# A change to a kernel

A Trainium2 kernel in raw Bass. Each change is traced through the code before it is run; then its result is given, and at the end why.

## The inputs

From the reference program:

~~~python
kernel_name = 'mk_prb_d2_jaxref_r8_95a273'
~~~

The reference program's inputs, by name, type and shape:

~~~text
L0_attn_x: float32 [2, 1024, 256]
L0_attn_W_rvk: float32 [768, 256]
L0_attn_W_out: float32 [256, 256]
L0_attn_time_decay: float32 [256]
L0_attn_time_first: float32 [256]
L0_ffn_Wr: float32 [256, 4]
L0_ffn_br: float32 [4]
L0_ffn_Wg: float32 [4, 256, 1024]
L0_ffn_Wu: float32 [4, 256, 1024]
L0_ffn_Wd: float32 [4, 1024, 256]
L1_attn_block_values: float32 [128, 64, 64, 16]
L1_attn_cols: int32 [128]
L1_attn_rows: int32 [128]
L1_ffn_weight: float32 [256, 256]
L1_ffn_rram_variation: float32 [256, 256]
~~~

## The kernel

This version passes the check below. Parts that the changes do not touch are left out, as marked.

~~~python
from contextlib import ExitStack
import numpy as np
import concourse.bass as bass
from concourse import mybir
F32 = mybir.dt.float32
I32 = mybir.dt.int32
F32R = mybir.dt.float32r
ALU = mybir.AluOpType
ACT = mybir.ActivationFunctionType
AX = mybir.AxisListType
ds = bass.ds
P = 128
BATCH, SEQ, C = 2, 1024, 256
NT = BATCH * SEQ // P
KC = C // P
NE, FF = 4, 1024
# ... lines 17 to 19 left out
QT = 512
ROUNDS = BATCH * SEQ // QT
# ... lines 22 to 31 stand in the diff
UNIT = 12
EXPS = 6
STATE = 5
RP = 6
def col_of(i):
    b, half, m = i // 8, (i % 8) // 4, i % 4
    return (2 * half + b) * QT + m * P
def build(nc, x, w_rvk, w_out, decay, first, w_r, b_r, w_g, w_u, w_d, blocks, cols, rows, w_t, rram, out):
    x_v = x.rearrange("(i p) c -> p i c", p=P)
    out_v = out.rearrange("(i p) c -> p i c", p=P)
    slots_x = nc.dram_tensor("slots_x", (LOADS * P, C), F32).ap()
    slots_y = nc.dram_tensor("slots_y", (MT * P, C), F32).ap()
    with ExitStack() as ctx:
        place = {}
        def sb(name, shape, dt=F32):
            place[name] = -(-nc.sbuf_base // 32) * 32
            return ctx.enter_context(nc.sbuf_tensor(name, shape, dt))
        def over(name, base, first_col, cols_):
            return nc.alloc_sbuf_tensor_at(name, [P, cols_], F32R, offset=place[base] + 4 * first_col)[:, :]
        def bank(name):
            return ctx.enter_context(nc.psum_tensor(name, [P, 512], F32))
        def sem(name):
            return ctx.enter_context(nc.semaphore(name))
# ... lines 55 to 59 left out
        kvr_loop = big[:, (NE - 1) * per_e:NE * per_e + per_r].rearrange("p (j c a t) -> p j c a t",
                                                                       j=ROUNDS - 1, c=KC, a=3)
        kvr0 = sb("kvr0", [P, 1, KC, 3, QT])
        at = 0
        def part(cols_):
            nonlocal at
            at += cols_
# ... lines 67 to 80 stand in the diff
        o0 = per_r + STATE * (QT + 1)
# ... lines 82 to 87 stand in the diff
        rr_sb = wk[:, o1 + 1024:o1 + 1536].rearrange("p (k c) -> p k c", k=KC)
        h = sb("h", [P, FF])
        th = sb("th", [P, 2, 512])
        h_t = sb("h_t", [P, KF, P])
# ... lines 92 to 98 stand in the diff
        wv = sb("wv", [P, KC])
        uv = sb("uv", [P, KC])
        carry = sb("carry", [P, KC, ROUNDS + 2, STATE])
# ... lines 102 to 105 left out
        before = th[:, 0, 0:P]
        after = h[:, 0:P]
        zero = h[:, P:P + C]
        iota = h_t[:, 0, :]
        iota_r = h_t[:, 1, :]
        ones = th[:, 0, P:2 * P]
# ... lines 112 to 114 left out
        rows_i = sb("rows_i", [P, NBLK], I32)
        cols_i = sb("cols_i", [P, NBLK], I32)
# ... lines 117 to 124 stand in the diff
        used_i = sb("used_i", [P, 1], I32)
        top_w = sb("top_w", [P, NT])
        stats = sb("stats", [P, NT, 6])
        mv = sb("mv", [P, NT, 2])
        ve = sb("ve", [P, NT])
        rstd = sb("rstd", [P, NT])
        nmr = sb("nmr", [P, NT])
        xq_r = over("xq_r", "big", yg_at, NT * C).rearrange("p (i c) -> p i c", i=NT)
        xqt_r = over("xqt_r", "tr", 0, NT * C).rearrange("p (k n) -> p k n", k=KC)
        wt_hi = over("wt_hi", "big", NE * per_e + o1 + 512, KC * C).rearrange("p (k c) -> p k c", k=KC)
        wt_lo = over("wt_lo", "th", 512, KC * C).rearrange("p (k c) -> p k c", k=KC)
        e2 = 2 * per_e
# ... lines 137 to 143 stand in the diff
        lg = b1[:, 0:64].rearrange("p (i e) -> p i e", e=NE)
        mx = b1[:, 64:80]
# ... lines 146 to 155 left out
        ps = b1[:, 444:508].rearrange("p (i e) -> p i e", e=NE)
        pos = b2[:, 0:16]
# ... lines 158 to 177 stand in the diff
        py = bank("py")
        pr = bank("pr")
# ... lines 180 to 186 stand in the diff
        s_we = [sem(f"s_we{n}") for n in range(NE)]
        s_wt = sem("s_wt")
# ... lines 189 to 208 left out
        s_gd = sem("s_gd")
# ... lines 210 to 213 left out
        s_ba = sem("s_ba")
# ... lines 215 to 226 left out
        s_rv = sem("s_rv")
        s_re = sem("s_re")
        s_wk = sem("s_wk")
# ... lines 230 to 233 left out
        s_l1 = sem("s_l1")
        s_gy = [sem(f"s_gy{n}") for n in range(4)]
        s_zz = sem("s_zz")
        s_at = sem("s_at")
        s_e = sem("s_e")
        s_a1 = sem("s_a1")
# ... lines 240 to 245 left out
        s_xq = sem("s_xq")
        s_xca = sem("s_xca")
# ... lines 248 to 276 stand in the diff
            def step(eng, ins):
                ins.then_inc(s, 1)
                count[0] += 1
                eng.wait_ge(s, count[0])
            return step
        E3_TILE = 9
        ROUND_TILES = 4
# ... lines 284 to 289 stand in the diff
                if s == MT:
                    return finish(s - 1)
                with eng.If(used > s):
                    tile_(s)
                    from_(s + 1)
                with eng.If(used < s + 1):
                    finish(s - 1)
            from_(MAYBE)
        def skip_counts(eng, pairs_):
            for s_, now, _ in pairs_:
# ... lines 300 to 322 stand in the diff
                sp.dma_start(x_in[:, 4 * n:4 * n + 4, :], x_v[:, 4 * n:4 * n + 4, :]).then_inc(s_x[n], 16)
            sp.dma_start(wrvk_sb[:, :, :], w_rvk.rearrange("(k p) c -> p k c", p=P)).then_inc(s_c, 16)
            sp.wait_ge(s_k, 1)
            sp.wait_ge(s_c, 16 * N_SMALL)
            sp.dma_start(slots_x.rearrange("(i p) c -> p i c", p=P),
# ... lines 328 to 338 left out
            def expert_here(e):
                sp.wait_ge(s_we[e], 48)
                sp.sem_inc(s_wt, 1)
            load_expert(0)
            sp.wait_ge(s_sc, 16 * NT)
            sp.dma_start(xs[:, :], slots_x[0:P, :]).then_inc(s_xs, 16)
            for n in range(RING):
                sp.dma_start(ring[:, n, :], blocks[n]).then_inc(s_bk[n], 16)
            full = NBLK // RING
            def refill(n, slot):
                sp.wait_ge(s_ba, n - RING + 2)
                sp.dma_start(ring[:, slot, :], blocks[ds(n, 1)].rearrange("a p w -> p (a w)"))\
                    .then_inc(s_bk[slot], 16)
# ... lines 352 to 357 left out
            sp.wait_ge(s_xs, 32)
# ... lines 359 to 361 left out
            sp.wait_ge(s_rv, RP * ROUNDS)
# ... lines 363 to 366 left out
            sp.wait_ge(s_wk, UNIT * KC * (ROUNDS - 1))
            load_expert(NE - 1)
            refills(E3_TURN, E3_TURN + 3)
            expert_here(NE - 1)
# ... lines 371 to 405 stand in the diff
                                    base=0, pattern=[[1, P]], channel_multiplier=-1))
            step(g, g.affine_select(out=after, in_=ones[:, :], compare_op=ALU.is_gt, fill=0.0,
                                    base=0, pattern=[[-1, P]], channel_multiplier=1))
            step(g, g.iota(iota, pattern=[[1, P]], base=0, channel_multiplier=0,
                           allow_small_or_imprecise_dtypes=True))
            step(g, g.iota(iota_r, pattern=[[-1, P]], base=P, channel_multiplier=0,
# ... lines 412 to 419 left out
            g.tensor_tensor(w_lo, wrvk_sb[:, :, :], w_hi.bitcast(F32), ALU.subtract).then_inc(s_wl, 1)
# ... lines 421 to 423 left out
            for i in range(NT):
                g.indirect_dma_start(out=slots_x, out_offset=bass.IndirectOffsetOnAxis(ap=pos_i[:, i:i + 1], axis=0),
# ... lines 426 to 439 stand in the diff
            for n in range(NBLK // RING * RING, NBLK):
                add_block(n, n % RING, n // RING + 1)
# ... lines 442 to 444 left out
            for i in range(NT):
                if i == 4:
                    g.memset(xc[:, :, :, 0:KS], 0.0).then_inc(s_zz, 1)
# ... lines 448 to 456 stand in the diff
            a.dma_start(br_sb[:, :], b_r.partition_broadcast(P)).then_inc(s_c, 16)
            a.dma_start(dec[:, :], decay).then_inc(s_c, 16)
            a.dma_start(uv[:, :], first).then_inc(s_c, 16)
            a.dma_start(rows_i[:, :], rows.partition_broadcast(P)).then_inc(s_c, 16)
            a.dma_start(cols_i[:, :], cols.partition_broadcast(P)).then_inc(s_c, 16)
            a.dma_start(rc_i[:, 0:1], rows.unsqueeze(1)).then_inc(s_c, 16)
            a.dma_start(rc_i[:, 1:2], cols.unsqueeze(1)).then_inc(s_c, 16)
            for m in range(4):
                a.wait_ge(s_ve, m + 1)
                a.activation(ve[:, 4 * m:4 * m + 4], ve[:, 4 * m:4 * m + 4], ACT.Sqrt).then_inc(s_sd, 1)
            a.wait_ge(s_c, 16 * N_SMALL)
            a.activation(wr_2[:, :, 0:NE], wr_sb[:, :, :], ACT.Copy).then_inc(s_wh, 1)
            a.activation(w_hi, wrvk_sb[:, :, :], ACT.Copy).then_inc(s_wh, 1)
# ... lines 470 to 474 left out
            for g in range(ROUNDS):
                a.wait_ge(s_lt, g + 1)
                a.activation(lg_t[:, 512 * g:512 * g + 512], four[g][0:2 * NE, :], ACT.Copy).then_inc(s_lc, 1)
            a.activation(wv[:, :], dec[:, :], ACT.Exp).then_inc(s_cu, 1)
            def piece(j, p, src):
                c, kind = p // 3, p % 3
                a.wait_ge(s_rv, RP * j + p + 1)
                dst = (kvr_loop[:, j - 1] if j else kvr0[:, 0])[:, c, kind, :]
                if kind == 2:
                    a.activation(dst, src[:, :], ACT.Tanh, scale=0.5).then_inc(s_re, 1)
                else:
                    a.activation(dst, src[:, :], ACT.Copy).then_inc(s_re, 1)
            def exps(n, c):
                a.wait_ge(s_wk, UNIT * n + 3)
# ... lines 489 to 532 left out
            for n in range(2):
                a.sem_inc(s_ys[n], 16)
# ... lines 535 to 547 left out
            def all_tiles(unit):
                tile(0, 0, unit((1, 1)), first_tile=True)
                tile(1, 1, stored=0)
                with a.Fori(0, ROUNDS - 1) as it:
                    for jj in range(ROUND_TILES):
                        u = (it * 2 + (2 + jj // 2), jj // 2) if jj % 2 == 0 else None
# ... lines 554 to 559 stand in the diff
            e9 = a.value_load(eid_i[0:1, E3_TILE:E3_TILE + 1], min_val=0, max_val=NE - 1)
            with a.If(e9 > NE - 2):
                exps(1, 1)
                scaled(1, 1)
                with a.Fori(1, ROUNDS) as j:
# ... lines 565 to 570 left out
            def finish(s):
# ... lines 572 to 574 left out
                if m:
                    skip_counts(a, [(s_th, 2 * s + 2, 2 * m), (s_xe, s + 2, m), (s_ht, 2 * s + 2, 2 * m),
                                    (s_ye, s + 1, m)])
                    for q in range(s + 1, MT):
                        a.sem_inc(s_ys[q % 2], 16)
            rest(a, lambda s: tile(s, s % 2, stored=(s - 1) // 2 * 16), finish)
            a.activation(ve[:, 0:1], ve[:, 0:1], ACT.Sqrt).then_inc(s_q0, 1)
            def root(m):
                a.wait_ge(s_v1, m + 1)
                a.activation(ve[:, 4 * m:4 * m + 4], ve[:, 4 * m:4 * m + 4], ACT.Sqrt).then_inc(s_q1, 1)
# ... lines 585 to 596 left out
            a.wait_ge(s_zz, 1)
            for m in range(4):
                root(m)
                a.wait_ge(s_nm, m + 1)
                for i in range(4 * m, 4 * m + 4):
# ... lines 602 to 628 stand in the diff
            for n in range(NT // 2):
                t.wait_ge(s_xn, 2 * n + 2)
                for tt in range(2):
                    for k in range(KC):
                        q = (tt * KC + k) * P
                        mm = t.transpose(eight[n][:, q:q + P], xn[:, 2 * n + tt, k * P:(k + 1) * P], ident[:, :])
                mm.then_inc(s_tp, 1)
            def piece(j, p, dst):
# ... lines 637 to 639 left out
                for n, (w, src, k) in enumerate(parts):
                    mm = t.matmul(dst[:, :], w[:, k, w0:w0 + P], src[:, k, j * QT:(j + 1) * QT],
                                  start=(n == 0), stop=(n == len(parts) - 1))
                mm.then_inc(s_rv, 1)
# ... lines 644 to 651 left out
            for g in range(ROUNDS):
                t.wait_ge(s_ta, 2 * g + 2)
                t.wait_ge(s_tv, 2 * g + 2)
                for n, (src, k) in enumerate((src, k) for src in (x_hi, x_lo) for k in range(KC)):
                    mm = t.matmul(four[g][0:2 * NE, :], wr_2[:, k, :], src[:, k, chunk_of[g] * QT:(chunk_of[g] + 1) * QT],
                                  start=(n == 0), stop=(n == 2 * KC - 1))
                mm.then_inc(s_lt, 1)
            t.wait_ge(s_wl, 2)
            pieces(0, 2)
            for g in range(ROUNDS):
                t.wait_ge(s_lc, g + 1)
                for i in range(4 * g, 4 * g + 4):
                    mm = t.matmul(pr[:, NE * i:NE * i + NE], lg_t[:, i * P:(i + 1) * P], fold[0:2 * NE, :],
                                  start=True, stop=True)
            mm.then_inc(s_lg, 1)
            pieces(2, 4)
            t.wait_ge(s_oh, 1)
            t.matmul(pr[:, 64:128], before[:, :], oh.rearrange("p i e -> p (i e)"), start=True, stop=True)
            t.matmul(pr[:, 128:192], ones[:, :], oh.rearrange("p i e -> p (i e)"), start=True, stop=True)\
                .then_inc(s_cn, 1)
            pieces(4, 9)
            t.wait_ge(s_fb, 1)
            t.matmul(pr[:, 0:P], first_b, before[:, :], start=True, stop=True).then_inc(s_gp, 1)
# ... lines 675 to 682 stand in the diff
                for dst, w_at in ((pg[f], 0), (pu[f], up_at)):
                    for k in range(KC):
                        mm = t.matmul(dst[:, :], xs_t[:, par, k, :],
                                      big[:, ds(e * per_e + (w_at + k * FF + 512 * f), 512)],
                                      start=(k == 0), stop=(k == KC - 1))
                mm.then_inc(s_gu, 1)
            def turn_h(s, f):
                t.wait_ge(s_h, 2 * s + f + 1)
                for k in range(4):
                    q = 4 * f + k
                    mm = t.transpose(pt[f][:, k * P:(k + 1) * P], h[:, q * P:(q + 1) * P], ident[:, :])
                mm.then_inc(s_tr, 1)
            def turn_slots(s):
                t.wait_ge(s_xs, 16 * (s + 1))
                for k in range(KC):
                    mm = t.transpose(pr[:, k * P:(k + 1) * P], xs[:, k * P:(k + 1) * P], ident[:, :])
                mm.then_inc(s_xt, 1)
            def down(s):
# ... lines 701 to 703 left out
                for k in range(KF):
                    mm = t.matmul(py[:, 0:C], h_t[:, k, :], big[:, ds(e * per_e + (down_at + k * C), C)],
                                  start=(k == 0), stop=(k == KF - 1))
                mm.then_inc(s_y, 1)
# ... lines 708 to 729 left out
            t.wait_ge(s_re, RP * ROUNDS - 3)
# ... lines 731 to 744 left out
            t.wait_ge(s_l1, 64)
            t.wait_ge(s_wk, UNIT * 2 * ROUNDS)
            def attend(i):
                t.matmul(eight[i // 2][:, C * (i % 2):C * (i % 2) + C], ident[:, :], x1[:, i, :],
                         start=True, stop=False)
                for k in range(KC):
                    mm = t.matmul(eight[i // 2][:, C * (i % 2):C * (i % 2) + C], tr[:, k, col_of(i):col_of(i) + P], wout_sb[:, k, :],
                                  start=False, stop=(k == KC - 1))
                mm.then_inc(s_at, 1)
# ... lines 754 to 758 left out
                attend(i)
            def dense(i):
# ... lines 761 to 825 stand in the diff
            v.wait_ge(s_k, N_CONST)
            for m in range(5):
                if m < 4:
                    own = range(4 * m, 4 * m + 4)
                    v.wait_ge(s_x[m], 16)
                    for i in own:
                        ins = v.bn_stats(stats[:, i, :], x_in[:, i, :])
                    step(v, ins)
                    for i in own:
                        ins = v.bn_aggr(mv[:, i, :], stats[:, i, :])
# ... lines 836 to 838 left out
                if m:
                    v.wait_ge(s_sd, m)
                    step(v, v.reciprocal(rstd[:, 4 * m - 4:4 * m], ve[:, 4 * m - 4:4 * m]))
                    for i in range(4 * m - 4, 4 * m):
                        v.tensor_scalar(xn[:, i, :], x_in[:, i, :], mv[:, i, 0:1], rstd[:, i:i + 1],
                                        ALU.subtract, ALU.mult).then_inc(s_xn, 1)
            step(v, v.tensor_tensor(fold[:, :], ident[:, 0:NE], ident[:, NE:2 * NE], ALU.add))
            for n in range(NT // 2):
                v.wait_ge(s_ta, n + 1)
                own = slice(col_of(2 * n), col_of(2 * n) + 2 * P)
# ... lines 849 to 862 left out
            for e in range(1, NE):
                ins = v.tensor_tensor(oh[:, :, e], eq[:, :, e], seen, ALU.is_gt)
# ... lines 865 to 867 left out
            ins.then_inc(s_oh, 1)
            v.wait_ge(s_cn, 1)
            total = pr[:, 128:192].rearrange("p (i e) -> p e i", e=NE)
            for e in range(NE):
                ins = v.tensor_tensor_scan(incl[:, e, :], ones[:, 0:NT], total[:, e, :], 0.0, ALU.mult, ALU.add)
# ... lines 873 to 882 left out
            step(v, v.tensor_tensor(ps, ps, t_beg.unsqueeze(1).to_broadcast([P, NT, NE]), ALU.add))
            step(v, v.tensor_tensor(ps, ps, oh, ALU.mult))
            step(v, v.tensor_reduce(pos, ps, AX.X, ALU.add))
            step(v, v.tensor_copy(pos_i[:, :], pos))
            step(v, v.tensor_copy(used_i[:, :], t_end[:, NE - 1:NE]))
            step(v, v.tensor_tensor(ecmp, tiles[:, :].unsqueeze(2).to_broadcast([P, LOADS, 3]),
# ... lines 889 to 901 stand in the diff
            v.tensor_scalar(first_b, ones[:, :], firstc, None, ALU.mult).then_inc(s_fb, 1)
            step(v, v.tensor_tensor(tmp, same, iota_r, ALU.mult))
            step(v, v.tensor_reduce(fidx, tmp, AX.X, ALU.max))
            step(v, v.tensor_scalar(fidx, fidx, -1.0, float(P), ALU.mult, ALU.add))
            step(v, v.tensor_scalar(same, iota, fidx, None, ALU.is_equal))
            v.wait_ge(s_el, 1)
            step(v, v.tensor_reduce(sums, ex, AX.X, ALU.add))
            step(v, v.reciprocal(top_w[:, :], sums))
            v.wait_ge(s_gp, 1)
            step(v, v.tensor_tensor(tmp, same, pr[:, 0:P], ALU.mult))
            step(v, v.tensor_reduce(gid, tmp, AX.X, ALU.add))
# ... lines 913 to 924 stand in the diff
            step(v, v.memset(carry[:, :, :, 1:STATE], 0.0))
            v.wait_ge(s_cu, 1)
            step(v, v.tensor_scalar(wv[:, :], wv[:, :], -1.0, None, ALU.mult))
            step(v, v.tensor_tensor(hs[:, 0, :], wv[:, :], uv[:, :], ALU.add))
            v.tensor_scalar(hs[:, 1, :], hs[:, 0, :], 0.0, None, ALU.min).then_inc(s_hs, 1)
            v.wait_ge(s_hs, 1)
            v.tensor_scalar(hs[:, 0, :], hs[:, 0, :], -1.0, 0.0, ALU.mult, ALU.min).then_inc(s_hs, 1)
# ... lines 932 to 1022 left out
            def sums_of(m):
# ... lines 1024 to 1030 left out
                v.wait_ge(s_a1, 4 * m + 4)
# ... lines 1032 to 1034 left out
                for i in own:
                    ins = v.bn_aggr(mv[:, i, :], stats[:, i, :])
                step(v, ins)
                v.tensor_scalar(ve[:, 4 * m:4 * m + 4], mv[:, 4 * m:4 * m + 4, 1], EPS, None, ALU.add).then_inc(s_v1, 1)
            def normalise(m):
                v.wait_ge(s_q1, m + 1)
                own = slice(4 * m, 4 * m + 4)
                step(v, v.reciprocal(rstd[:, own], ve[:, own]))
                v.scalar_tensor_tensor(out=nmr[:, own], in0=mv[:, own, 0], scalar=-1.0, in1=rstd[:, own],
                                       op0=ALU.mult, op1=ALU.mult).then_inc(s_nm, 1)
                for i in range(4 * m, 4 * m + 4):
                    b, r = i // 8, 2 * (i % 8)
                    v.tensor_scalar(xc[0:64, b, r, KS - 1:KS - 1 + C], x1[0:64, i, :], mv[0:64, i, 0:1],
                                    rstd[0:64, i:i + 1], ALU.subtract, ALU.mult).then_inc(s_ln, 1)
            for m in range(4):
                sums_of(m)
                if m == 0:
                    v.wait_ge(s_zz, 1)
                normalise(m)
            v.wait_ge(s_ln, NT)
            def quantise(b):
                v.wait_ge(s_lo, 8 * b + 8)
                for q in range(2):
                    rows_ = slice(64 * q, 64 * q + 64)
                    src = xc[rows_, b, q:NROW:2, KS - 1 - q:KS - 1 - q + C]
                    dst = xq_r[rows_, 8 * b:8 * b + 8, :]
                    step(v, v.tensor_scalar(dst, src, TH_X, None, ALU.is_gt))
# ... lines 1062 to 1134 stand in the diff
        "w_out": a["L0_attn_W_out"].T,
        "decay": chunks(a["L0_attn_time_decay"]),
        "first": chunks(a["L0_attn_time_first"]),
        "w_r": a["L0_ffn_Wr"],
        "b_r": a["L0_ffn_br"],
# ... lines 1140 to 1146 stand in the diff
        "rram": a["L1_ffn_rram_variation"].T,
    }
# ... lines 1149 to 1156 left out
~~~

## The check

Each version is built for the chip and then run in the instruction-level simulator with its race detector on. The run must end, and the outputs must be finite and agree with the reference within bounds. A version can fail by a data race, a semaphore race, a deadlock, NaN or inf, wrong values, a read of memory that it has not written, or a refusal by the build. The simulator fills memory that was never written with NaN and refuses most reads of bytes that still belong to an earlier tile.

## Change 1, to the kernel above

~~~diff
--- before.py
+++ after.py
@@ -22,10 +22,11 @@
 NBLK, BS, KS = 128, 64, 16
 NROW = SEQ // BS
 TAPS = KS // 2
-SPAN = C + TAPS
 XW = C + KS
-SLOTS = 16
+MACROS = 8
 BW = KS * BS // 2
+MW = 2 * BW
+TRASH = MACROS * TAPS * 2
 RING = 4
 TH_X, TH_W, SC_W = 0.33, 0.2, 0.6
 EPS = 1e-5
@@ -67,14 +68,16 @@
             assert at <= NE * per_e
             return big[:, at - cols_:at]
         xc = part(BATCH * NROW * XW).rearrange("p (b r u) -> p b r u", b=BATCH, r=NROW)
-        z = part(NROW * BATCH * SPAN).rearrange("p (r b s) -> p r b s", r=NROW, b=BATCH)
         yg_at = at
         yg = part(NT * C).rearrange("p (i c) -> p i c", i=NT)
         tr = sb("tr", [P, KC, NT * P])
-        acc = sb("acc", [P, (SLOTS + 1) * BW])
+        acc_cols = MACROS * MW
+        acc = sb("acc", [P, acc_cols + KC * 3 * C])
+        assert KC * 3 * C >= MW
         x_in = acc[:, 0:NT * C].rearrange("p (i c) -> p i c", i=NT)
         xn = acc[:, NT * C:2 * NT * C].rearrange("p (i c) -> p i c", i=NT)
-        accs = acc[:, :].rearrange("p (g w) -> p g w", w=BW)
+        acc_runs = acc[:, :].rearrange("p (g o) -> p g o", o=BS)
+        acc_taps = acc[:, 0:acc_cols].rearrange("p (g j w) -> p g j w", g=MACROS, j=TAPS)
         ring = sb("ring", [P, RING, BW])
         wk = big[:, NE * per_e:]
         opq = wk[:, per_r:per_r + STATE * (QT + 1)].rearrange("p (a t) -> p a t", a=STATE)
@@ -82,6 +85,7 @@
         b1, b2 = (wk[:, o0 + n * QT:o0 + (n + 1) * QT] for n in range(2))
         b3 = opq[:, 1, 1:QT + 1]
         x1 = wk[:, 0:NT * C].rearrange("p (i c) -> p i c", i=NT)
+        x1_rows = x1.rearrange("p (b r) c -> p b r c", b=BATCH)
         o1 = NT * C
         wout_sb = wk[:, o1:o1 + KC * C].rearrange("p (k c) -> p k c", k=KC)
         wt_sb = wk[:, o1 + 512:o1 + 1024].rearrange("p (k c) -> p k c", k=KC)
@@ -92,7 +96,7 @@
         y_sb = sb("y_sb", [P, 2, C])
         xs = sb("xs", [P, C])
         xs_t = sb("xs_t", [P, 2, KC, P])
-        wrvk_sb = sb("wrvk_sb", [P, KC, 3 * C])
+        wrvk_sb = acc[:, acc_cols:].rearrange("p (k c) -> p k c", k=KC)
         wr_sb = sb("wr_sb", [P, KC, NE])
         br_sb = sb("br_sb", [P, NE])
         dec = sb("dec", [P, KC])
@@ -117,8 +121,10 @@
         rc_i = sb("rc_i", [P, 2], I32)
         slot_i = sb("slot_i", [P, NBLK], I32)
         spill = sb("spill", [P, NBLK])
-        srow_i = sb("srow_i", [P, SLOTS], I32)
-        scol_i = sb("scol_i", [P, SLOTS], I32)
+        lower = sb("lower", [P, 1])
+        rp_i = sb("rp_i", [P, 1], I32)
+        srow_i = sb("srow_i", [P, MACROS], I32)
+        scol_i = sb("scol_i", [P, MACROS], I32)
         pairs_i = sb("pairs_i", [P, 1], I32)
         pos_i = sb("pos_i", [P, NT], I32)
         eid_i = sb("eid_i", [P, LOADS], I32)
@@ -137,7 +143,7 @@
         x_hi = over("x_hi", "tr", 0, NT * P * KC).rearrange("p (k n) -> p k n", k=KC)
         x_lo = over("x_lo", "big", e2, NT * P * KC).rearrange("p (k n) -> p k n", k=KC)
         w_hi = over("w_hi", "big", e2 + NT * P * KC, KC * 3 * C).rearrange("p (k c) -> p k c", k=KC)
-        w_lo = over("w_lo", "wrvk_sb", 0, KC * 3 * C).rearrange("p (k c) -> p k c", k=KC)
+        w_lo = over("w_lo", "acc", acc_cols, KC * 3 * C).rearrange("p (k c) -> p k c", k=KC)
         wr_2 = over("wr_2", "big", e2 + NT * P * KC + KC * 3 * C, KC * 2 * NE).rearrange("p (k e) -> p k e", k=KC)
         assert NT * P * KC + KC * 3 * C + KC * 2 * NE <= per_e
         lg_t = big[0:2 * NE, 3 * per_e:3 * per_e + NT * P]
@@ -158,20 +164,17 @@
         ecmp = b2[:, 16:16 + 3 * LOADS].rearrange("p (s e) -> p s e", e=3)
         eid = b2[:, 80:80 + LOADS]
         key = b2[:, 128:256]
+        odd = key
         same = b2[:, 256:384]
         tmp = b2[:, 384:512]
         first_b = b3[:, 0:128]
         gid_d = b3[:, 128:256]
         row_b = b3[:, 256:384]
         col_b = b3[:, 384:512]
-        sel = opq[:, 2, 0:SLOTS]
+        sel = opq[:, 2, 0:MACROS]
         sm = opq[:, 3, 0:16]
         keyc, seenc, firstc, fidx, gid, rowf, colf = (sm[:, n:n + 1] for n in range(7))
-        wbuf = h[:, :].rearrange("p (n w) -> p n w", n=2)
-        spare = th[:, 0, :]
-        half_rows = NROW // 2
-        shifted = tr[:, :, :].rearrange("p k n -> p (k n)").rearrange("p (n b c) -> p n b c", n=half_rows, b=BATCH)
-        res = x1.rearrange("p i c -> p (i c)").rearrange("p (n b c) -> p n b c", n=half_rows, b=BATCH)
+        spare = h[:, :].rearrange("p (j q o) -> p j q o", j=TAPS, q=2)
         pg = [bank("pg0"), bank("pg1")]
         pu = [bank("pu0"), bank("pu1")]
         pt = [bank("pt0"), bank("pt1")]
@@ -180,7 +183,6 @@
         four = [pg[0], pu[0], pg[1], pu[1]]
         seven = pt + [py] + four
         eight = four + pt + [py, pr]
-        dense_bank = [py, pr]
         s_x = [sem(f"s_x{n}") for n in range(4)]
         s_c = sem("s_c")
         s_zf = sem("s_zf")
@@ -248,29 +250,19 @@
         s_w1 = sem("s_w1")
         s_qt = sem("s_qt")
         s_qe = sem("s_qe")
-        s_j = sem("s_j")
         s_f = sem("s_f")
         s_fa = sem("s_fa")
-        s_wb = sem("s_wb")
         s_z1 = sem("s_z1")
-        s_z0 = sem("s_z0")
-        s_zp = sem("s_zp")
         s_za = sem("s_za")
         s_sd2 = sem("s_sd2")
         s_sp = sem("s_sp")
         s_sv = sem("s_sv")
-        s_sh = sem("s_sh")
-        s_sw = sem("s_sw")
-        s_fz = sem("s_fz")
-        s_fg = sem("s_fg")
         s_o = sem("s_o")
         block = ctx.enter_context(nc.Block())
-        N_CONST = 10
+        N_CONST = 12
         E3_TURN = 22
         EXPS_AT = 12
         SLOTS_AT = 22
-        FIRST_SLOTS = 4
-        DENSE_TURN = 4
         N_SMALL = 9
         def stepper(s):
             count = [0]
@@ -284,6 +276,7 @@
         LOOP = 2
         TAIL = LOOP + ROUND_TILES * (ROUNDS - 1)
         MAYBE = MT - 2
+        LATE_LOADS = TAIL + 1
         def rest(eng, tile_, finish):
             used = eng.value_load(used_i[0:1, 0:1], min_val=NT, max_val=MT)
             def from_(s):
@@ -300,23 +293,6 @@
                 eng.wait_ge(s_, now)
             for s_, _, more in pairs_:
                 eng.sem_inc(s_, more)
-        POOL_ROWS = (0, 2, 4)
-        VECTOR_ROWS = (6, 7, 1, 3, 5)
-        STORE_ORDER = (6, 0, 7, 1, 2, 3, 5, 4)
-        VECTOR_SHIFTS = (6, 7)
-        def shift_halves(copy, jj, s_done):
-            copy(shifted[0:64, jj], z[64:128, 2 * jj, :, TAPS:TAPS + C]).then_inc(s_done, 1)
-            copy(shifted[64:128, jj], z[0:64, 2 * jj + 1, :, 0:C]).then_inc(s_done, 1)
-        def combine(eng, pairs_, s_done):
-            for jj in pairs_:
-                if jj in VECTOR_SHIFTS:
-                    eng.wait_ge(s_sw, 2 * len(VECTOR_SHIFTS))
-                else:
-                    eng.wait_ge(s_sh, 2 * jj + 2)
-                eng.tensor_tensor(res[0:64, jj], z[0:64, 2 * jj, :, 0:C], shifted[0:64, jj], ALU.add)\
-                    .then_inc(s_done, 1)
-                eng.tensor_tensor(res[64:128, jj], z[64:128, 2 * jj + 1, :, TAPS:TAPS + C],
-                                  shifted[64:128, jj], ALU.add).then_inc(s_done, 1)
         @block.sync
         def _(sp):
             for n in range(4):
@@ -371,35 +347,27 @@
             refills(E3_TURN + 3, full)
             for n in range(full * RING, NBLK):
                 refill(n, n % RING)
-            sp.wait_ge(s_wk, UNIT * 2 * ROUNDS)
-            sp.dma_start(wout_sb, w_out.rearrange("(k p) c -> p k c", p=P)).then_inc(s_l1, 16)
-            sp.dma_start(x1, x_v).then_inc(s_l1, 16)
-            sp.dma_start(wt_sb, w_t.rearrange("(k p) c -> p k c", p=P)).then_inc(s_l1, 16)
-            sp.dma_start(rr_sb, rram.rearrange("(k p) c -> p k c", p=P)).then_inc(s_l1, 16)
             sp.wait_ge(s_cv, 1)
             many = sp.value_load(pairs_i[0:1, 0:1], min_val=0, max_val=NBLK)
-            with sp.If(many > SLOTS):
-                sp.wait_ge(s_zp, SLOTS + 2)
+            with sp.If(many > MACROS):
                 sp.wait_ge(s_ht, 2 * MT)
                 with sp.Fori(0, NBLK) as n:
                     sp.wait_ge(s_sp, n + 1)
-                    sp.dma_start(spare, blocks[ds(n, 1)].rearrange("a p w -> p (a w)")).then_inc(s_sd2, 16)
-            done = [0, 0]
-            for jj in STORE_ORDER:
-                own = int(jj in POOL_ROWS)
-                done[own] += 2
-                if own:
-                    sp.wait_ge(s_fg, done[1])
-                else:
-                    sp.wait_ge(s_fz, done[0] + 1)
-                sp.dma_start(out_v[:, jj:NT:NROW // 2, :], res[:, jj]).then_inc(s_o, 16)
-            sp.wait_ge(s_o, 16 * (NROW // 2))
+                    for q in range(2):
+                        sp.dma_start(spare[:, :, q, :], blocks[ds(n, 1)].rearrange("a p (j o) -> p (a j) o", j=TAPS))\
+                            .then_inc(s_sd2, 16)
+            for n in range(NT // 2):
+                sp.wait_ge(s_fa, 2 * n + 2)
+                sp.dma_start(out_v[:, 2 * n:2 * n + 2, :], x1[:, 2 * n:2 * n + 2, :]).then_inc(s_o, 16)
+            sp.wait_ge(s_o, 16 * (NT // 2))
         @block.gpsimd
         def _(g):
             step = stepper(s_k)
             step(g, g.memset(zero, 0.0))
             step(g, g.memset(ones[:, :], 1.0))
             step(g, g.memset(ident[:, :], 0.0))
+            step(g, g.memset(lower[0:64, :], 0.0))
+            step(g, g.memset(lower[64:128, :], 1.0))
             step(g, g.affine_select(out=ident[:, :], in_=ident[:, :], compare_op=ALU.not_equal, fill=1.0,
                                     base=0, pattern=[[-1, P]], channel_multiplier=1))
             step(g, g.affine_select(out=before[:, :], in_=ones[:, :], compare_op=ALU.is_gt, fill=0.0,
@@ -426,14 +394,17 @@
                                      in_=xn[:, i, :], in_offset=None).then_inc(s_sc, 16)
             g.wait_ge(s_sc, 16 * NT)
             g.wait_ge(s_tp, NT // 2)
-            g.memset(acc[:, :], 0.0).then_inc(s_ba, 1)
+            step(g, g.memset(acc[:, 0:acc_cols], 0.0))
             g.wait_ge(s_cv, 1)
+            g.wait_ge(s_rv, RP * ROUNDS)
+            g.memset(acc[:, acc_cols:acc_cols + MW], 0.0).then_inc(s_ba, 1)
             def add_block(n, place, turn):
-                slot = g.value_load(slot_i[0:1, ds(n, 1)], min_val=0, max_val=SLOTS)
+                slot = g.value_load(slot_i[0:1, ds(n, 1)], min_val=0, max_val=TRASH)
                 g.wait_ge(s_bk[place], 16 * turn)
                 g.wait_ge(s_ba, n + 1)
-                a = accs[:, ds(slot, 1), :].rearrange("p a w -> p (a w)")
-                g.tensor_tensor(a, a, ring[:, place, :], ALU.add).then_inc(s_ba, 1)
+                a = acc_runs[:, ds(slot, TAPS, 2), :]
+                g.tensor_tensor(a, a, ring[:, place, :].rearrange("p (j o) -> p j o", j=TAPS), ALU.add)\
+                    .then_inc(s_ba, 1)
             with g.Fori(0, NBLK // RING) as i:
                 for n in range(RING):
                     add_block(RING * i + n, n, i + 1)
@@ -448,9 +419,6 @@
                 g.indirect_dma_start(out=yg[:, i, :], out_offset=None, in_=slots_y,
                                      in_offset=bass.IndirectOffsetOnAxis(ap=pos_i[:, i:i + 1], axis=0))\
                     .then_inc(s_gy[i // 4], 16)
-            g.memset(z, 0.0).then_inc(s_zz, 1)
-            g.wait_ge(s_fz, 1)
-            combine(g, POOL_ROWS, s_fg)
         @block.scalar
         def _(a):
             a.dma_start(wr_sb[:, :, :], w_r.rearrange("(k p) e -> p k e", p=P)).then_inc(s_c, 16)
@@ -554,6 +522,12 @@
                         tile(it * ROUND_TILES + (LOOP + jj), (LOOP + jj) % 2, unit(u),
                              stored=(it * 2 + (LOOP + jj - 1) // 2) * 16)
                 for s in range(TAIL, MAYBE):
+                    if s == LATE_LOADS:
+                        a.wait_ge(s_wk, UNIT * 2 * ROUNDS)
+                        a.dma_start(x1, x_v).then_inc(s_l1, 16)
+                        a.dma_start(wout_sb, w_out.rearrange("(k p) c -> p k c", p=P)).then_inc(s_l1, 16)
+                        a.dma_start(wt_sb, w_t.rearrange("(k p) c -> p k c", p=P)).then_inc(s_l1, 16)
+                        a.dma_start(rr_sb, rram.rearrange("(k p) c -> p k c", p=P)).then_inc(s_l1, 16)
                     tile(s, s % 2, stored=(s - 1) // 2 * 16)
             a.wait_ge(s_zf, 32)
             a.wait_ge(s_pos, 1)
@@ -602,27 +576,10 @@
                     normalise(i)
                 for i in range(4 * m, 4 * m + 4):
                     shift(i)
-            a.wait_ge(s_ba, NBLK + 1)
-            def weights(it):
-                for n in range(2):
-                    a.wait_ge(s_zp, it * 2 + (n + 1))
-                    a.activation(wbuf[:, n, :], accs[:, ds(it * 2 + n, 1), :].rearrange("p a w -> p (a w)"), ACT.Copy)\
-                        .then_inc(s_wb, 1)
-            a.sem_inc(s_wb, FIRST_SLOTS)
-            with a.Fori(FIRST_SLOTS // 2, DENSE_TURN) as it:
-                weights(it)
             for i in range(NT):
                 a.wait_ge(s_qt, i + 1)
                 a.activation(xqt_r[:, :, col_of(i):col_of(i) + P],
-                             pt[i % 2][:, 0:KC * P].rearrange("p (k n) -> p k n", k=KC), ACT.Copy).then_inc(s_qe, 1)
-            with a.Fori(DENSE_TURN, SLOTS // 2) as it:
-                weights(it)
-            a.wait_ge(s_f, NT)
-            a.wait_ge(s_za, SLOTS + 2)
-            a.wait_ge(s_fz, 1)
-            for jj in range(NROW // 2):
-                if jj not in VECTOR_SHIFTS:
-                    shift_halves(lambda out_, in_: a.activation(out_, in_, ACT.Copy), jj, s_sh)
+                             four[i % 2][:, 0:KC * P].rearrange("p (k n) -> p k n", k=KC), ACT.Copy).then_inc(s_qe, 1)
         @block.tensor
         def _(t):
             t.wait_ge(s_k, N_CONST)
@@ -675,8 +632,8 @@
             pieces(9, 12)
             t.wait_ge(s_gd, 1)
             t.matmul(pr[:, 0:P], ones[:, :], gid_d, start=True, stop=True)
-            t.matmul(pr[:, 128:128 + SLOTS], row_b, sel, start=True, stop=True)
-            t.matmul(pr[:, 144:144 + SLOTS], col_b, sel, start=True, stop=True)
+            t.matmul(pr[:, 128:128 + MACROS], row_b, sel, start=True, stop=True)
+            t.matmul(pr[:, 144:144 + MACROS], col_b, sel, start=True, stop=True)
             t.matmul(pr[:, 160:161], first_b, ones[:, 0:1], start=True, stop=True).then_inc(s_gt, 1)
             pieces(12, SLOTS_AT)
             def gate_up(s, par, f, e):
@@ -761,65 +718,55 @@
                 t.wait_ge(s_qe, i + 1)
                 if i >= 2:
                     t.wait_ge(s_fa, i - 1)
+                dst = four[2 + i % 2][:, 0:C]
                 parts = [(k, w) for k in range(KC) for w in (wt_hi, wt_lo)]
                 for n, (k, w) in enumerate(parts):
-                    mm = t.matmul(dense_bank[i % 2][:, 0:C], xqt_r[:, k, col_of(i):col_of(i) + P],
+                    mm = t.matmul(dst, xqt_r[:, k, col_of(i):col_of(i) + P],
                                   w[:, k, :], start=(n == 0), stop=(n == 2 * KC - 1))
                 mm.then_inc(s_f, 1)
             t.wait_ge(s_zz, 1)
             t.wait_ge(s_ba, NBLK + 1)
-            pz = [(pg[0], pg[1]), (pu[0], pu[1])]
-            def conv_one(w, c, b, dst):
-                for j in range(TAPS // 2):
-                    mm = t.matmul(dst[:, 0:SPAN], w[:, j * P:(j + 1) * P],
-                                  xc[:, b, ds(c, 1), 2 * j:2 * j + SPAN].rearrange("p a u -> p (a u)"),
-                                  start=(j == 0), stop=(j == TAPS // 2 - 1))
-                return mm
             for b in range(BATCH):
                 t.wait_ge(s_xca, (b + 1) * NT)
                 t.wait_ge(s_ln, (b + 1) * NT // 2)
                 t.wait_ge(s_lo, (b + 1) * NT // 2)
-                t.wait_ge(s_a1, NT // 2 * (b + 1))
-                for s in range(FIRST_SLOTS):
+                for s in range(MACROS):
+                    t.wait_ge(s_a1, NT // 2 if s < MACROS // 2 else NT)
+                    if b:
+                        t.wait_ge(s_za, s + 1)
                     c = t.value_load(scol_i[0:1, s:s + 1], min_val=0, max_val=NROW - 1)
-                    conv_one(accs[:, s, :], c, b, eight[b * FIRST_SLOTS + s]).then_inc(s_z1, 1)
-            def conv(w, c, banks):
-                for b in range(BATCH):
-                    mm = conv_one(w, c, b, banks[b])
-                return mm
-            t.sem_inc(s_zp, FIRST_SLOTS + 2)
-            def turn(it):
-                for n in range(2):
-                    s = it * 2 + n
-                    c = t.value_load(scol_i[0:1, ds(s, 1)], min_val=0, max_val=NROW - 1)
-                    t.wait_ge(s_wb, s + 1)
-                    t.wait_ge(s_za, s + 1)
-                    conv(wbuf[:, n, :], c, pz[n]).then_inc(s_zp, 1)
-            with t.Fori(FIRST_SLOTS // 2, DENSE_TURN) as it:
-                turn(it)
+                    for j in range(TAPS):
+                        mm = t.matmul(eight[s][:, 0:C], acc_taps[:, s, j, :],
+                                      xc[:, b, ds(c, 1), 2 * j:2 * j + C].rearrange("p a u -> p (a u)"),
+                                      start=(j == 0), stop=(j == TAPS - 1))
+                    mm.then_inc(s_z1, 1)
+            many = t.value_load(pairs_i[0:1, 0:1], min_val=0, max_val=NBLK)
+            with t.If(many > MACROS):
+                t.wait_ge(s_za, 2 * MACROS)
+                t.sem_inc(s_sp, 1)
+                with t.Fori(0, NBLK) as n:
+                    c = t.value_load(cols_i[0:1, ds(n, 1)], min_val=0, max_val=NROW - 1)
+                    t.wait_ge(s_sd2, n * 32 + 32)
+                    t.wait_ge(s_sv, n + 1)
+                    for j in range(TAPS):
+                        mm = t.matmul(pt[0][:, :].rearrange("p (b u) -> p b u", b=BATCH),
+                                      spare[:, j, :, :].rearrange("p q o -> p (q o)"),
+                                      xc[:, :, ds(c, 1), 2 * j:2 * j + C].rearrange("p b a u -> p b (a u)"),
+                                      start=(j == 0), stop=(j == TAPS - 1))
+                    mm.then_inc(s_sp, 1)
             t.wait_ge(s_w1, 1)
+            t.wait_ge(s_za, MACROS + 4)
             for i in range(NT):
                 t.wait_ge(s_xq, 2 * (i // 8) + 2)
                 if i >= 2:
                     t.wait_ge(s_qe, i - 1)
                 for k in range(KC):
-                    mm = t.matmul(pt[i % 2][:, k * P:(k + 1) * P], xq_r[:, i, k * P:(k + 1) * P],
+                    mm = t.matmul(four[i % 2][:, k * P:(k + 1) * P], xq_r[:, i, k * P:(k + 1) * P],
                                   ident_r[:, :], start=True, stop=True)
                 mm.then_inc(s_qt, 1)
                 if i:
                     dense(i - 1)
             dense(NT - 1)
-            with t.Fori(DENSE_TURN, SLOTS // 2) as it:
-                turn(it)
-            many = t.value_load(pairs_i[0:1, 0:1], min_val=0, max_val=NBLK)
-            with t.If(many > SLOTS):
-                t.sem_inc(s_sp, 1)
-                with t.Fori(0, NBLK) as n:
-                    c = t.value_load(cols_i[0:1, ds(n, 1)], min_val=0, max_val=NROW - 1)
-                    t.wait_ge(s_sd2, n * 16 + 16)
-                    t.wait_ge(s_sv, n + 1)
-                    t.wait_ge(s_za, SLOTS + 2)
-                    conv(spare, c, pz[0]).then_inc(s_sp, 1)
         @block.vector
         def _(v):
             step = stepper(s_p)
@@ -889,13 +836,18 @@
                                     t_end[:, 0:3].unsqueeze(1).to_broadcast([P, LOADS, 3]), ALU.is_ge))
             step(v, v.tensor_reduce(eid, ecmp, AX.X, ALU.add))
             v.tensor_copy(eid_i[:, :], eid).then_inc(s_pos, 1)
-            step(v, v.scalar_tensor_tensor(out=key, in0=rows_i[:, :], scalar=float(NROW), in1=cols_i[:, :],
+            step(v, v.tensor_scalar(slot_i[:, :], rows_i[:, :], 1, None, ALU.arith_shift_right))
+            step(v, v.tensor_scalar(rp_i[:, :], rc_i[:, 0:1], 1, None, ALU.arith_shift_right))
+            step(v, v.scalar_tensor_tensor(out=key, in0=slot_i[:, :], scalar=float(NROW), in1=cols_i[:, :],
                                            op0=ALU.mult, op1=ALU.add))
-            step(v, v.scalar_tensor_tensor(out=keyc, in0=rc_i[:, 0:1], scalar=float(NROW), in1=rc_i[:, 1:2],
+            step(v, v.scalar_tensor_tensor(out=keyc, in0=rp_i[:, :], scalar=float(NROW), in1=rc_i[:, 1:2],
                                            op0=ALU.mult, op1=ALU.add))
-            step(v, v.tensor_copy(rowf, rc_i[:, 0:1]))
+            step(v, v.tensor_copy(rowf, rp_i[:, :]))
             step(v, v.tensor_copy(colf, rc_i[:, 1:2]))
             step(v, v.tensor_scalar(same, key, keyc, None, ALU.is_equal))
+            step(v, v.scalar_tensor_tensor(out=odd, in0=slot_i[:, :], scalar=-2.0, in1=rows_i[:, :],
+                                           op0=ALU.mult, op1=ALU.add))
+            step(v, v.tensor_copy(rows_i[:, :], slot_i[:, :]))
             step(v, v.tensor_tensor(tmp, same, after, ALU.mult))
             step(v, v.tensor_reduce(seenc, tmp, AX.X, ALU.add))
             step(v, v.tensor_scalar(firstc, seenc, 0.0, None, ALU.is_equal))
@@ -913,12 +865,15 @@
             step(v, v.tensor_scalar(gid_d, ident[:, :], gid, None, ALU.mult))
             step(v, v.tensor_scalar(row_b, ones[:, :], rowf, None, ALU.mult))
             step(v, v.tensor_scalar(col_b, ones[:, :], colf, None, ALU.mult))
-            v.tensor_scalar(sel, iota[:, 0:SLOTS], gid, firstc, ALU.is_equal, ALU.mult).then_inc(s_gd, 1)
+            v.tensor_scalar(sel, iota[:, 0:MACROS], gid, firstc, ALU.is_equal, ALU.mult).then_inc(s_gd, 1)
             v.wait_ge(s_gt, 1)
-            step(v, v.tensor_scalar(slot_i[:, :], pr[:, 0:P], float(SLOTS), None, ALU.min))
-            step(v, v.tensor_scalar(spill[:, :], pr[:, 0:P], float(SLOTS), None, ALU.is_ge))
-            step(v, v.tensor_copy(srow_i[:, :], pr[:, 128:128 + SLOTS]))
-            step(v, v.tensor_copy(scol_i[:, :], pr[:, 144:144 + SLOTS]))
+            step(v, v.scalar_tensor_tensor(out=tmp, in0=pr[:, 0:P], scalar=float(2 * TAPS), in1=odd, op0=ALU.mult, op1=ALU.add))
+            step(v, v.tensor_scalar(slot_i[:, :], tmp, float(TRASH), None, ALU.min))
+            step(v, v.tensor_scalar(tmp, odd, lower[:, 0:1], None, ALU.is_equal))
+            step(v, v.scalar_tensor_tensor(out=spill[:, :], in0=pr[:, 0:P], scalar=float(MACROS), in1=tmp,
+                                           op0=ALU.is_ge, op1=ALU.mult))
+            step(v, v.tensor_copy(srow_i[:, :], pr[:, 128:128 + MACROS]))
+            step(v, v.tensor_copy(scol_i[:, :], pr[:, 144:144 + MACROS]))
             v.tensor_copy(pairs_i[:, :], pr[:, 160:161]).then_inc(s_cv, 1)
             step(v, v.tensor_copy(ident_r[:, :], ident[:, :]))
             step(v, v.memset(carry[:, :, :, 0:1], -1e38))
@@ -1062,73 +1017,40 @@
                     v.scalar_tensor_tensor(out=dst, in0=src, scalar=-TH_X, in1=dst.bitcast(F32), op0=ALU.is_lt,
                                            op1=ALU.subtract).then_inc(s_xq, 1)
             quantise(0)
-            v.wait_ge(s_zz, 2)
-            def add_row(r, par, mask, s_done, before_):
-                zr = z[:, ds(r, 1), :, :].rearrange("p a b s -> p (a b) s")
-                v.wait_ge(s_done, before_)
-                for b in range(BATCH):
-                    src = (pg if par == 0 else pu)[b][:, 0:SPAN]
-                    if mask is None:
-                        ins = v.tensor_tensor(zr[:, b, :], zr[:, b, :], src, ALU.add)
-                    else:
-                        ins = v.scalar_tensor_tensor(out=zr[:, b, :], in0=src, scalar=mask, in1=zr[:, b, :],
-                                                     op0=ALU.mult, op1=ALU.add)
-                ins.then_inc(s_done, 1)
-            def turn(it):
-                for n in range(2):
-                    s = it * 2 + n
-                    r = v.value_load(srow_i[0:1, ds(s, 1)], min_val=0, max_val=NROW - 1)
-                    v.wait_ge(s_zp, s + 3)
-                    add_row(r, n, None, s_za, s + 2)
-            for s in range(FIRST_SLOTS):
-                r = v.value_load(srow_i[0:1, s:s + 1], min_val=0, max_val=NROW - 1)
-                for b in range(BATCH):
-                    v.wait_ge(s_z1, b * FIRST_SLOTS + s + 1)
-                    if s:
-                        v.wait_ge(s_z0, BATCH * s)
-                    zr = z[:, ds(r, 1), b, :].rearrange("p a s -> p (a s)")
-                    v.tensor_tensor(zr, zr, eight[b * FIRST_SLOTS + s][:, 0:SPAN], ALU.add).then_inc(s_z0, 1)
-            v.wait_ge(s_z0, BATCH * FIRST_SLOTS)
-            v.sem_inc(s_za, FIRST_SLOTS + 2)
+            def conv_sums(b):
+                for s in range(MACROS):
+                    r = v.value_load(srow_i[0:1, s:s + 1], min_val=0, max_val=NROW // 2 - 1)
+                    v.wait_ge(s_z1, b * MACROS + s + 1)
+                    if b or s:
+                        v.wait_ge(s_za, b * MACROS + s)
+                    rows_ = x1_rows[:, b, ds(r, 1), :].rearrange("p a c -> p (a c)")
+                    v.tensor_tensor(rows_, rows_, eight[s][:, 0:C], ALU.add).then_inc(s_za, 1)
+            conv_sums(0)
             quantise(1)
-            with v.Fori(FIRST_SLOTS // 2, DENSE_TURN) as it:
-                turn(it)
+            conv_sums(1)
+            v.wait_ge(s_za, 2 * MACROS)
+            many = v.value_load(pairs_i[0:1, 0:1], min_val=0, max_val=NBLK)
+            with v.If(many > MACROS):
+                v.sem_inc(s_sv, 1)
+                with v.Fori(0, NBLK) as n:
+                    r = v.value_load(rows_i[0:1, ds(n, 1)], min_val=0, max_val=NROW // 2 - 1)
+                    v.wait_ge(s_sp, n + 2)
+                    v.wait_ge(s_sv, n + 1)
+                    rows_ = x1_rows[:, :, ds(r, 1), :].rearrange("p b a c -> p b (a c)")
+                    v.scalar_tensor_tensor(out=rows_, in0=pt[0][:, :].rearrange("p (b u) -> p b u", b=BATCH),
+                                           scalar=spill[:, ds(n, 1)], in1=rows_, op0=ALU.mult, op1=ALU.add)\
+                        .then_inc(s_sv, 1)
+                v.wait_ge(s_sv, NBLK + 1)
             for i in range(NT):
                 v.wait_ge(s_f, i + 1)
-                v.tensor_tensor(x1[:, i, :], x1[:, i, :], dense_bank[i % 2][:, 0:C], ALU.add).then_inc(s_fa, 1)
-            v.wait_ge(s_fa, NT)
-            assert SLOTS // 2 == DENSE_TURN + 2 * BATCH
-            with v.Fori(0, BATCH) as b:
-                for q in range(2):
-                    v.wait_ge(s_za, b * 4 + (2 * DENSE_TURN + 2 + 2 * q))
-                    rows_ = slice(64 * q, 64 * q + 64)
-                    dst = z[rows_, q:NROW:2, ds(b, 1), TAPS * q:TAPS * q + C].rearrange("p r a c -> p r (a c)")
-                    v.tensor_tensor(dst, dst, x1[rows_, ds(b * 8, 8), :], ALU.add).then_inc(s_j, 1)
-                    v.wait_ge(s_j, b * 2 + (q + 1))
-                    turn(b * 2 + (DENSE_TURN + q))
-            many = v.value_load(pairs_i[0:1, 0:1], min_val=0, max_val=NBLK)
-            with v.If(many > SLOTS):
-                v.wait_ge(s_za, SLOTS + 2)
-                v.sem_inc(s_sv, 1)
-                with v.Fori(0, NBLK) as n:
-                    r = v.value_load(rows_i[0:1, ds(n, 1)], min_val=0, max_val=NROW - 1)
-                    v.wait_ge(s_sp, n + 2)
-                    add_row(r, 0, spill[:, ds(n, 1)], s_sv, n + 1)
-                v.wait_ge(s_sv, NBLK + 1)
-            v.wait_ge(s_za, SLOTS + 2)
-            v.wait_ge(s_j, 2 * BATCH)
-            v.wait_ge(s_f, NT)
-            v.memset(ve[:, 0:1], 0.0).then_inc(s_fz, 1)
-            for jj in VECTOR_SHIFTS:
-                shift_halves(v.tensor_copy, jj, s_sw)
-            combine(v, VECTOR_ROWS, s_fz)
+                v.tensor_tensor(x1[:, i, :], x1[:, i, :], four[2 + i % 2][:, 0:C], ALU.add).then_inc(s_fa, 1)
 def kernel(**inputs):
     import concourse.bacc as bacc
     from concourse.bass_utils import run_bass_kernel_spmd
     a = {k: np.asarray(v) for k, v in inputs.items()}
     def chunks(v):
         return v.reshape(KC, P).T
-    blk = a["L1_attn_block_values"].reshape(NBLK, BS, BS, 2, TAPS // 2, 2)
+    blk = a["L1_attn_block_values"].reshape(NBLK, BS, BS, TAPS, 2)
     arrays = {
         "x": a["L0_attn_x"].reshape(BATCH * SEQ, C),
         "w_rvk": a["L0_attn_W_rvk"].T,
@@ -1140,7 +1062,7 @@
         "w_g": a["L0_ffn_Wg"],
         "w_u": a["L0_ffn_Wu"],
         "w_d": a["L0_ffn_Wd"],
-        "blocks": blk.transpose(0, 5, 2, 4, 3, 1).reshape(NBLK, P, BW),
+        "blocks": blk.transpose(0, 4, 2, 3, 1).reshape(NBLK, P, BW),
         "cols": a["L1_attn_cols"],
         "rows": a["L1_attn_rows"],
         "w_t": a["L1_ffn_weight"].T,
~~~

### Trace

1. Diff inventory.
- Constants: `SPAN` and `SLOTS` go; `MACROS = 8`, `MW = 1024` and `TRASH = 128` arrive.
- `z` is gone, so `yg_at` drops. `acc` becomes 8192 + 1536 columns, and `wrvk_sb` and `w_lo` move to its tail. `acc_runs`, `acc_taps` and `x1_rows` are new views.
- `lower`, `rp_i`, narrower `srow_i`/`scol_i`, `odd = key`, and `spare` on `h`.
- Ten semaphores and the shift/combine helpers are removed. `N_CONST` goes 10 to 12.
- SP: layer-1 loads leave, the spill loads two halves, the store reads `x1`. Pool: two memsets, a split `acc` memset, a wait on `s_rv`, strided adds.
- ACT: late loads at tile 15, no weight copies. PE: eight-tap convolution in `eight[s]`, a spill loop, dense work in `four`.
- Vector: pair keys, `conv_sums`, spill adds, dense adds. Host: `blk` layout.

2. Does the tail of `acc` collide with its aliases? `x_in` is 0..4095 and `xn` 4096..8191. `wrvk_sb` is 8192..9727. They are disjoint. The first memset stops at `acc_cols`. The trash memset covers 8192..9215 and follows `g.wait_ge(s_rv, RP * ROUNDS)`, the 24th piece, hence the last matmul reading `w_lo`. Net space shrinks: +1024 columns for `acc`, -1536 for `wrvk_sb`.

3. Can the new `s_rv` wait deadlock? Pool holds `s_ba` at 0 until all 24 pieces end, and SP's `refill` waits on `s_ba`. The scatters that feed `xs` come before the wait, and the first `xs` load and four ring loads come before any refill. Printed calls `refills(E3_TURN, ...)` come after SP's own `s_rv` wait. Where the earlier refills stand is in lines left out, as is PE's order for pieces 22 and 23. No printed line shows a cycle, so this stays a residual risk.

4. Pool constants: two extra `step` calls match 10 + 2. The later stepped memset raises `s_k` further from the same engine, in order. `lower[64:128]` starts at partition 64, and both halves are written before `s_k` reaches 12.

5. Slot arithmetic. A run is 64 columns. Slot = 16·gid + odd, and `ds(slot, TAPS, 2)` takes runs slot..slot+14. For gid 0, even: 0, 2, ..., 14. For gid 3, odd: 49..63. For gid 7, odd: 113..127. For gid 8 or above the min gives 128, runs 128..142, columns up to 9151, inside the zeroed 9215. `acc_taps` puts run 16g+2j+q at tap j, half q, which is the same address. Each add waits `s_ba >= n + 1`.

6. Key code: `slot_i = rows >> 1`, int32 in and out; the Trainium skill (DVE scalar operands page) has shifts exact on raw bits, and the immediate is integer 1. `odd` overwrites `key` only after `same` is made. `rows_i` is overwritten only after `odd` reads it. `odd` = rows - 2·pair is 0 or 1. Each `scalar_tensor_tensor` has one PSUM input, `pr`, and an SBUF `in1`, so it is legal. `tmp` is rewritten after `slot_i` is stepped. `s_cv` still fires last after the `pr` reads.

7. Host layout: partition = parity·64 + input, column = j·64 + output, so tap = 2j + parity. Lower `xc` starts at KS-1 = 15 and upper at 14, as `quantise` shows. The conv reads 2j..2j+255, last 14..269. Lower data ends at 270 and upper at 269, so every column is either the zero pad or data. The old half split (tap = 8h + 2j + parity with a shift of `TAPS`) gives the same sum. Outputs 0..63 are even rows and 64..127 odd rows, which is exactly `x1[:, 8b + pair]`.

8. Moved `yg`: `xc` is 2·16·272 = 8704 columns and `yg` ends at 12800, inside 24576, now over experts 1 and 2. The gather reads `slots_y`; its waits are partly left out, but it needs every Y tile stored, which follows the last weight read. The `z` memset had only `s_zz` value 2 as its signal, and no printed wait still asks for 2.

9. Late loads: is ACT stuck at tile 15? TAIL = 2 + 12 = 14, and MAYBE exceeds 15 with `MT` at least 18. ACT's units run n = 2..7 in tiles 2..13, so all exponentials are issued before the wait for 96 on `s_wk`. The target, `wk` 0..5631, has the same guard as the removed SP loads. `s_l1` still totals 64. Vector's unit placement is left out; nothing printed makes it follow tile 15.

10. PSUM for b = 0: slots 0..3 reuse attend banks of tiles 0..7 after `s_a1 >= 8`; slots 4..7 wait 16. Do other readers remain on banks 4..7, since `s_ln` is only 8? The statistics reads are in left-out lines around the `s_a1` wait. The three lines after it fit statistics on `x1`, but this cannot be proved. `s_a1` does not depend on PE convolutions, so no cycle forms.

11. For b = 1, PE waits `s_za >= s + 1`: bank s has been drained by the first sums. Vector waits `s_z1 >= b·8 + s + 1` and its own `s_za`. Slot 0: 1 and none. Slot 7: 8 and 7. Second batch, last: 16 and 15. Total 16. ACT's reads of `x1` for tiles 0..7 precede `s_lo >= 8`, which PE waits before `s_z1`; batch 1 needs 16. Vector's `quantise(1)` does not need batch-1 convolutions.

12. Spill, when pairs exceed 8: PE starts `s_sp` at 1 after `s_za` 16, and SP's `s_ht` wait protects `h`. Trip 0: two DMAs bring `s_sd2` to 32, PE waits 32 and `s_sv >= 1`, and `s_sp` becomes 2. Vector waits 2 and raises `s_sv` to 2. Trip 127: 4096, 128, 129. Requiring the full total of both DMAs covers the shared semaphore. The output is two 256-column halves of one bank. Mask `(gid >= 8) * (odd == lower)` selects the proper partition half. Unused macro slots have zero weights and row 0, and add zero.

13. Dense tail: the wait `MACROS + 4` = 12 means banks 0..3 are drained for batch 1. Transposes use banks 0 and 1, dense 2 and 3, while vector may still read 4..7. Later reuse waits `s_qe >= i - 1` and `s_fa >= i - 1`: i = 2 asks 1, i = 15 asks 14. Vector's `v.wait_ge(s_za, 2 * MACROS)`, and `s_sv` 129 on spill, orders the `x1` read-modify-write. Stores wait `s_fa` 2n+2, last 16.

14. Weighing. The riskiest printed access is the trash region over the old projection weights, closed by `g.wait_ge(s_rv, RP * ROUNDS)`. What remains rests on unseen lines: refill order (a deadlock) and the readers of the attend banks (a race). Neither is shown by printed code, so the forecast is that the version should pass.

Verdict before the run: it passes the check (chance of passing: 80 in 100).

### Result

The version passed the check. It also gave the right result on a Trainium2 chip.

## Why change 1 passed

A near version failed with a data race:

~~~text
PsumBankConflict: PSUM bank conflict (core 0): DVE READ(pg0) and the earlier PE WRITE(pg0) both use PSUM bank 0, partitions 0-31, and nothing orders them: the earlier instruction is PE instruction #749 and engine DVE is only synchronized with PE instructions through #741.
Prior Instruction I-4035 :  PE Matmult out=[dt.float32@pg0_set+256:[[512, 128], [1, 256]]] in=[dt.float32@big_set:R[PE_tmp_4033][[31237, 128], [1, 256]], dt.float32@acc_set+1920:[[9728, 128], [1, 128]]] start_tensor_calc=False stop_tensor_calc=True tile_size=(128, 128) tile_position=(0, 0)  update:S[s_z1]++1
[cut]
~~~

From that version to this one:

~~~diff
--- before.py
+++ after.py
@@ -294,6 +294,4 @@
             for s_, _, more in pairs_:
                 eng.sem_inc(s_, more)
-        def tile_bank(b, s):
-            return eight[b * 4 + s // 2][:, C * (s % 2):C * (s % 2) + C]
         @block.sync
         def _(sp):
@@ -397,7 +395,8 @@
             g.wait_ge(s_sc, 16 * NT)
             g.wait_ge(s_tp, NT // 2)
-            g.memset(acc[:, 0:acc_cols], 0.0).then_inc(s_ba, 1)
+            step(g, g.memset(acc[:, 0:acc_cols], 0.0))
             g.wait_ge(s_cv, 1)
             g.wait_ge(s_rv, RP * ROUNDS)
+            g.memset(acc[:, acc_cols:acc_cols + MW], 0.0).then_inc(s_ba, 1)
             def add_block(n, place, turn):
                 slot = g.value_load(slot_i[0:1, ds(n, 1)], min_val=0, max_val=TRASH)
@@ -732,9 +731,11 @@
                 t.wait_ge(s_ln, (b + 1) * NT // 2)
                 t.wait_ge(s_lo, (b + 1) * NT // 2)
-                t.wait_ge(s_a1, NT // 2 * (b + 1))
                 for s in range(MACROS):
+                    t.wait_ge(s_a1, NT // 2 if s < MACROS // 2 else NT)
+                    if b:
+                        t.wait_ge(s_za, s + 1)
                     c = t.value_load(scol_i[0:1, s:s + 1], min_val=0, max_val=NROW - 1)
                     for j in range(TAPS):
-                        mm = t.matmul(tile_bank(b, s), acc_taps[:, s, j, :],
+                        mm = t.matmul(eight[s][:, 0:C], acc_taps[:, s, j, :],
                                       xc[:, b, ds(c, 1), 2 * j:2 * j + C].rearrange("p a u -> p (a u)"),
                                       start=(j == 0), stop=(j == TAPS - 1))
@@ -755,5 +756,5 @@
                     mm.then_inc(s_sp, 1)
             t.wait_ge(s_w1, 1)
-            t.wait_ge(s_za, MACROS)
+            t.wait_ge(s_za, MACROS + 4)
             for i in range(NT):
                 t.wait_ge(s_xq, 2 * (i // 8) + 2)
@@ -1024,5 +1025,5 @@
                         v.wait_ge(s_za, b * MACROS + s)
                     rows_ = x1_rows[:, b, ds(r, 1), :].rearrange("p a c -> p (a c)")
-                    v.tensor_tensor(rows_, rows_, tile_bank(b, s), ALU.add).then_inc(s_za, 1)
+                    v.tensor_tensor(rows_, rows_, eight[s][:, 0:C], ALU.add).then_inc(s_za, 1)
             conv_sums(0)
             quantise(1)
~~~

The easiest place to break was PSUM bank sharing between PE's convolution and Vector's sums. In `conv_sums`, Vector waits only for slot s (`s_z1` at b·8+s+1), while PE is free to go on to slot s+1. That is safe because both use `eight[s][:, 0:C]`, one bank per slot.

The near version's `tile_bank` gave slots 0 and 1 the two halves of `eight[0]`, `pg0`. Its message shows a PE write at `pg0`+256 with weights at 1920 = 1·1024 + 7·128: slot 1, tap 7, batch 0. The unordered DVE read was likely slot 0's sum. DVE was synchronized through #741, eight PE instructions before #749, which fits the eight taps of one slot. Different columns did not help: the message and the Trainium skill's PSUM page both treat an unordered same-bank, same-quadrant access as a conflict.

One bank per slot makes both batches share all eight banks, so `t.wait_ge(s_za, s + 1)` drains bank s before batch 1. `t.wait_ge(s_za, MACROS + 4)` = 12 then drains banks 0..3 before the transposes and dense matmuls take `four`. The `s_a1` wait of 8 for slots 0..3 and 16 for 4..7 matches the attend tiles in those banks.

The trace in hindsight. The forecast was right. Steps 11 and 13 decided it through reuse of bank s and the wait of 12, though no step said outright that neighbouring slots of one batch need separate banks, and step 14 ranked the trash region as riskiest instead. Step 1 is false in "Ten semaphores": eight are removed (`s_j`, `s_wb`, `s_z0`, `s_zp`, `s_sh`, `s_sw`, `s_fz`, `s_fg`). Step 6 is too wide in two places: the `scalar_tensor_tensor` calls for `key`, `keyc` and `odd` have no PSUM input, and the page it names states exactness for logical shifts, while the code uses `ALU.arith_shift_right`. Steps 3, 8, 9 and 10 rested partly on left-out lines, step 9 also on an assumed `MT` of at least 18. The pass settles the doubts of steps 3 and 10 for the checked inputs: no deadlock and no reported race. Whether the spill branch was taken is not shown.

To carry over. When matmul outputs are assigned anew to PSUM, check the bank of the slot PE writes next against the one Vector is still reading, since separate columns of one bank do not separate them, and then recount each wait that guards reuse of a bank.
